# A change to a kernel

A Trainium2 kernel in Tile for eight cores. Each change is traced through the code before it is run; then its result is given, and at the end why.

## The inputs

From the reference program:

~~~python
kernel_name = 'mk_prb_d1_jaxref_r2_9d93a5'
~~~

The reference program's inputs, by name, type and shape, before any split over the cores:

~~~text
L0_attn_x: bfloat16 [2, 4096, 512]
L0_attn_A_ssm: bfloat16 [512, 16]
L0_attn_B_ssm: bfloat16 [512, 16]
L0_attn_C_ssm: bfloat16 [512, 16]
L0_attn_D_ssm: bfloat16 [512]
L0_attn_scale1: bfloat16 [512]
L0_attn_scale2: bfloat16 [512]
L0_attn_w1: bfloat16 [512, 2048]
L0_attn_b1: bfloat16 [2048]
L0_attn_w2: bfloat16 [2048, 512]
L0_attn_b2: bfloat16 [512]
L0_ffn_w_gate: bfloat16 [1408, 512]
L0_ffn_w_up: bfloat16 [1408, 512]
L0_ffn_w_down: bfloat16 [512, 1408]
~~~

## The kernel

This version passes the check below.

~~~python
import ml_dtypes
import numpy as np
import concourse.bass as bass
from concourse import mybir
from concourse.libnrt import (
    PhysicalAddress,
    get_dma_mask_from_physical,
    logical_to_physical_core_id,
)
BF = mybir.dt.bfloat16
F32 = mybir.dt.float32
U16 = mybir.dt.uint16
ALU = mybir.AluOpType
AF = mybir.ActivationFunctionType
AX = mybir.AxisListType.X
ET = mybir.EngineType
ALL = [list(range(8))]
def input_shard_spec():
    all8 = ("core_a", "core_b", "hbm")
    return {
        "L0_attn_x": ("core_a", ("core_b", "hbm"), None),
        "L0_attn_A_ssm": (all8, None),
        "L0_attn_B_ssm": (all8, None),
        "L0_attn_C_ssm": (all8, None),
        "L0_attn_D_ssm": (all8,),
        "L0_attn_scale1": (all8,),
        "L0_ffn_w_gate": ("core_a", ("core_b", "hbm")),
        "L0_ffn_w_up": ("core_a", ("core_b", "hbm")),
        "L0_ffn_w_down": (all8, None),
    }
def _consts():
    eye = np.eye(128, dtype=np.float32)
    mats = np.zeros((128, 128 + 128 + 8 + 512), np.float32)
    mats[:, 0:128] = eye
    mats[:, 128:256] = eye[::-1]
    for p in range(128):
        mats[p, 256 + p // 16] = 1.0
        for m in range(8):
            mats[p, 264 + m * 64:264 + (m + 1) * 64] = 1.0 if m == p // 16 else 0.0
    f = np.zeros((128, 20 + 128 + 129 + 128), np.float32)
    f[:, 0] = -np.arange(128)
    f[:, 2:4] = -1.0 / 512
    f[:, 4:6] = 1.0 / 512
    f[:, 6:8] = 1e-5
    f[:, 8:10] = 1e-6
    f[:, 10:14] = -0.5
    f[:, 14] = -1.0
    f[:, 15] = 1.0
    dt = np.exp(np.linspace(np.log(0.001), np.log(0.1), 16)).astype(np.float32)
    f[:, 20:148] = np.tile(dt, 8)[None]
    f[:, 148:277] = -np.arange(129, dtype=np.float32)[None]
    f[:, 277:405] = eye
    return mats.astype(ml_dtypes.bfloat16), f
def kernel(tc, ins, outs):
    nc = tc.nc
    full = lambda t: t[tuple(slice(None) for _ in t.shape)]
    ins = {k: full(v) for k, v in ins.items()}
    outs = [full(o) for o in outs]
    V, S, G, PE = nc.vector, nc.scalar, nc.gpsimd, nc.tensor
    x_d = ins["L0_attn_x"][0]
    out = outs[0].rearrange("b s d -> (b s) d")
    mats_np, f_np = _consts()
    mats_d = nc.inline_tensor(mats_np)
    f_d = nc.inline_tensor(f_np)
    kr_d = nc.dram_tensor("kr_d", [256, 64], BF)
    PIECES = [(c, 0, 512) for c in range(7)] + [(7, 0, 256), (7, 256, 256)]
    lands = [nc.dram_tensor(f"land{i}", [8, 128, n], BF) for i, (_, _, n) in enumerate(PIECES)]
    from contextlib import ExitStack
    with ExitStack() as es:
        P = es.enter_context(tc.sbuf_pool(name="main", bufs=1))
        ps = es.enter_context(tc.psum_pool(name="ps", bufs=1))
        es.enter_context(tc.manual_schedule(engines={ET.PE, ET.DVE, ET.Activation, ET.Pool, ET.SP}))
        def psum(tag, shape, dt=F32):
            bufs = {"gu": 4, "tp": 2, "mm": 2}[tag]
            return ps.tile(shape, dt, tag=tag, name=tag, bufs=bufs)
        def T(shape, dt=BF, name=None, tag=None, bufs=1):
            return P.tile(shape, dt, name=name, tag=tag or name, bufs=bufs)
        TT, TS = V.tensor_tensor, V.tensor_scalar
        GT = G.tensor_tensor
        act = S.activation
        NB = (24, 20)
        wraw = T([128, 11, 128], name="wraw", tag="w1")
        def load_w(n0, n1, engs):
            for a, k in enumerate(("w_gate", "w_up")):
                engs[a].dma_start(out=wraw[a * 64:(a + 1) * 64, n0:n1], in_=ins[f"L0_ffn_{k}"].rearrange("(n p) h -> p n h", p=64)[:, n0:n1])
        load_w(0, 6, (nc.sync, nc.scalar))
        xs = T([128, 8, 512], name="xs")
        xv = x_d.rearrange("(c p) d -> p c d", p=128)
        cm = T([128, mats_np.shape[1]], name="cm")
        cf = T([128, f_np.shape[1]], F32, name="cf")
        nc.sync.dma_start(out=xs[:, 0:2], in_=xv[:, 0:2])
        nc.sync.dma_start(out=cf[:], in_=f_d[:, :])
        load_w(6, 11, (nc.sync, nc.sync))
        nc.sync.dma_start(out=cm[:], in_=mats_d[:, :])
        nc.sync.dma_start(out=xs[:, 2:4], in_=xv[:, 2:4])
        nc.sync.dma_start(out=xs[:, 4:8], in_=xv[:, 4:8])
        ident, flip, mask8 = cm[:, 0:128], cm[:, 128:256], cm[:, 256:264]
        maskx = cm[:, 264:776]
        negj = cf[:, 0:1]
        cneg, c512, ceps, ceps6, chalf = (cf[:, 2 * i:2 * i + 2] for i in range(1, 6))
        cm1, c1 = cf[:, 14:15], cf[:, 15:16]
        dtr = cf[:, 20:148]
        iota, idf = cf[:, 148:277], cf[:, 277:405]
        abc = T([8, 3, 128], name="abc")
        for i, k in enumerate("ABC"):
            G.dma_start(out=abc[:, i], in_=ins[f"L0_attn_{k}_ssm"].rearrange("(g m) n -> g (m n)", m=8))
        s1g = T([8, 8], name="s1g")
        G.dma_start(out=s1g[:], in_=ins["L0_attn_scale1"].rearrange("(g m) -> g m", m=8))
        ds = T([1, 2, 64], name="ds")
        G.dma_start(out=ds[:, 0], in_=ins["L0_attn_D_ssm"].unsqueeze(0))
        G.dma_start(out=ds[:, 1], in_=ins["L0_attn_scale1"].unsqueeze(0))
        wgu_t = T([128, 11264], name="wgu", tag="wgu")
        wgu = [wgu_t[:, 0:8 * 768].rearrange("p (r f) -> p r f", r=8), wgu_t[:, 8 * 768:11264].rearrange("p (r f) -> p r f", r=8)]
        ur = T([128, 8, 512], name="ur", tag="ur")
        ucols = ur[:].rearrange("p r (c m) -> p m (r c)", m=64)
        yr = T([128, 8, 512], name="yr")
        x1v = lambda c: yr[:, :, c * 64:(c + 1) * 64]
        wd = T([128, 8, 704], name="wd")
        xnp = T([128, 8, 4, 16, 8], name="xnp")
        xqT = T([128, 4, 1024], name="xqT")
        us = T([128, 8, 8, 64], name="us", tag="us")
        vp = T([128, 8, 8, 128], name="vp", tag="big1")
        D0 = T([128, 8, 2, 32], F32, name="D0", tag="hT7")
        kr = T([128, 2, 64], name="kr")
        si = T([128, 8, 2, 32], name="si")
        def scales(amax, np_, n, tag, bufs=1):
            s = T([128, n], name=f"s_{tag}", bufs=bufs)
            r = T([128, n], name=f"r_{tag}", bufs=bufs)
            TS(s[0:np_], amax, 1.0 / 6.0, 1e-12, op0=ALU.mult, op1=ALU.max)
            yield
            with nc.allow_low_precision("block scale reciprocal"):
                V.reciprocal(r[0:np_], s[0:np_])
                yield
            return s, r
        def scales_to(s, r, amax):
            TS(s, amax, 1.0 / 6.0, 1e-12, op0=ALU.mult, op1=ALU.max)
            yield
            with nc.allow_low_precision("block scale reciprocal"):
                V.reciprocal(r, s)
                yield
        def round4(xr, m):
            TS(m.bitcast(U16), xr.bitcast(U16), 0x7FFF, None, op0=ALU.bitwise_and)
            yield
            TS(m, m, 64.0, 96.0, op0=ALU.mult, op1=ALU.max)
            yield
            TT(xr, xr, m, op=ALU.add)
            yield
            TT(xr, xr, m, op=ALU.subtract)
            yield
        def gather(i, dst, src):
            inc = cc.remote_dma_broadcast_einops(dst, src, remote_sem=cc.sems[i], repeat="R p f -> S p R f")
            cc.wait_inc(cc.sems[i], inc, acquire=[dst])
        def exchange(i, dst, src):
            inc = cc.remote_dma_broadcast_einops(dst, src, remote_sem=cc.sems[i], rearrange="R p S f -> S p R f")
            cc.wait_inc(cc.sems[i], inc, acquire=[dst])
        def run(*gens):
            live, vals = list(enumerate(gens)), [None] * len(gens)
            while live:
                nxt = []
                for i, g in live:
                    try:
                        next(g)
                        nxt.append((i, g))
                    except StopIteration as e:
                        vals[i] = e.value
                live = nxt
            return vals[0] if len(vals) == 1 else vals
        def w_quant(u, eng):
            c = NB[u] // 4
            raw = wraw[:, 6 * u:6 * u + c].rearrange("p n (b j) -> p (n b) j", j=16)
            wam = T([128, 48], F32, name="wam", bufs=2)
            V.tensor_reduce(wam[:, 0:8 * c], raw, axis=AX, op=ALU.max, apply_absolute_value=True)
            yield
            s, r = yield from scales(wam[:, 0:8 * c], 128, 8 * c, f"w{u}")
            e = c * 128
            wx = T([128, 768], name="wx", tag="sc0", bufs=2)
            wm = T([128, 768], name="wm", tag="sc1", bufs=2)
            wq = T([128, 768], name="wq", tag="sc2", bufs=2)
            TT(wx[:, 0:e].rearrange("p (b j) -> p b j", j=16), raw, r[:].unsqueeze(2).broadcast_to([128, 8 * c, 16]), op=ALU.mult)
            yield
            yield from round4(wx[:, 0:e], wm[:, 0:e])
            eng.tensor_tensor(wq[:, 0:e].rearrange("p (c j b) -> p c b j", b=8, j=16), wx[:, 0:e].rearrange("p (c b j) -> p c b j", b=8, j=16), s[:].rearrange("p (c b) -> p c b", b=8).unsqueeze(3).broadcast_to([128, c, 8, 16]), op=ALU.mult)
            yield
            return wq
        def w_send(u, wq, xr=None):
            c = NB[u] // 4
            wT = T([128, 2, 16, NB[u]], name="wT", tag=("hT3", "hT2")[u])
            tp = psum("tp", [128, c, 2, 64], BF)
            for n in range(c):
                PE.transpose(tp[:, n].rearrange("p a q -> p (a q)"), wq[:, n * 128:(n + 1) * 128], ident)
            if xr:
                x_tr(xr)
            for a in range(2):
                S.copy(wT[:, a].rearrange("p j (n b) -> p n b j", b=4), tp[:, :, a].rearrange("p n (b j) -> p n b j", b=4))
            gather(u, wgu[u], wT[:].rearrange("p a j b -> p (a j b)"))
        nm = T([128, 8], F32, name="nm")
        vs = T([128, 8], F32, name="vs")
        rstd = T([128, 8], F32, name="rstd")
        kk = T([128, 8], F32, name="kk")
        nb = T([128, 8], F32, name="nb")
        def ln_sum(g, ks=(0, 1)):
            for c in (2 * g + k for k in ks):
                junk = T([128, 512], name="junk", bufs=1)
                act(junk[:], xs[:, c], AF.Identity, scale=-1.0 / 512, accum_out=nm[:, c:c + 1])
        def ln_sq(g):
            for c in (2 * g, 2 * g + 1):
                junk = T([128, 512], name="junk", bufs=1)
                act(junk[:], xs[:, c], AF.Square, bias=nm[:, c:c + 1], accum_out=vs[:, c:c + 1])
            q = slice(2 * g, 2 * g + 2)
            GT(vs[:, q], vs[:, q], c512, op=ALU.mult)
            GT(rstd[:, q], vs[:, q], ceps, op=ALU.add)
            GT(rstd[:, q], rstd[:, q], chalf, op=ALU.pow)
            GT(nb[:, q], nm[:, q], rstd[:, q], op=ALU.mult)
        fks = {}
        def ln_k(g):
            q = slice(2 * g, 2 * g + 2)
            GT(kk[:, q], rstd[:, q], rstd[:, q], op=ALU.mult)
            GT(kk[:, q], kk[:, q], vs[:, q], op=ALU.mult)
            GT(kk[:, q], kk[:, q], ceps6, op=ALU.add)
            GT(kk[:, q], kk[:, q], chalf, op=ALU.pow)
            for c in (2 * g, 2 * g + 1):
                fks[c] = T([128, 128], name="fk", bufs=4)
                GT(fks[c][:], flip, kk[:, c:c + 1].broadcast_to([128, 128]), op=ALU.mult)
        def ln_xn(g, ks=(0, 1)):
            for c in (2 * g + k for k in ks):
                act(xnp[:, c], xs[:, c].rearrange("p (k b j) -> p k j b", b=8, j=16), AF.Identity, bias=nb[:, c:c + 1], scale=rstd[:, c:c + 1])
        xn_nat = lambda c: xnp[:, c].rearrange("p k j b -> p k b j")
        def flips(g, ks=(0, 1)):
            for c in (2 * g + k for k in ks):
                fp = psum("mm", [128, 512])
                PE.matmul(fp[:], fks[c][:], xnp[:, c].rearrange("p k j b -> p (k j b)"), start=True, stop=True)
                S.copy(us[:, :, c, :].rearrange("p (k s) (b j) -> p k s b j", s=2, j=16), fp[:].rearrange("p (k j s b) -> p k s b j", k=4, j=16, s=2))
        def x_quant(c, n):
            cs = slice(c, c + n)
            xam = T([128, 64], F32, name="xam", bufs=2)
            s, r = T([128, 64], name="s_x", bufs=2), T([128, 64], name="r_x", bufs=2)
            m = n * 32
            V.tensor_reduce(xam[:, 0:m].rearrange("p (k b) -> p k b", b=8), xnp[:, cs].rearrange("p c k j b -> p (c k) b j"), axis=AX, op=ALU.max, apply_absolute_value=True)
            yield
            yield from scales_to(s[:, 0:m], r[:, 0:m], xam[:, 0:m])
            xr = T([128, 1024], name="xr", tag="sc0", bufs=2)
            xm = T([128, 1024], name="xm", tag="sc1", bufs=2)
            e = n * 512
            xrv = xr[:, 0:e].rearrange("p (k j b) -> p k j b", j=16, b=8)
            bc = lambda t: t[:, 0:m].rearrange("p (k b) -> p k b", b=8).unsqueeze(2).broadcast_to([128, n * 4, 16, 8])
            TT(xrv, xnp[:, cs].rearrange("p c k j b -> p (c k) j b"), bc(r), op=ALU.mult)
            yield
            yield from round4(xr[:, 0:e], xm[:, 0:e])
            TT(xrv, xrv, bc(s), op=ALU.mult)
            yield
            return c, n, xr
        def x_tr(cnx):
            c, n, xr = cnx
            tp = psum("tp", [128, n, 4, 128], BF)
            for i in range(4 * n):
                PE.transpose(tp[:, i // 4, i % 4], xr[:, i * 128:(i + 1) * 128], ident)
            S.copy(xqT[:, :, c * 128:(c + n) * 128].rearrange("p k (c t) -> p c k t", c=n), tp[:])
        ea = T([8, 128], F32, name="ea", tag="o", bufs=2)
        ac = T([8, 2, 128], F32, name="ac")
        om = T([8, 128], F32, name="om")
        rea = T([8, 128], F32, name="rea", tag="o", bufs=2)
        arow = T([128, 2, 8], F32, name="arow")
        dA128 = T([128, 8], F32, name="dA128")
        mc = T([128, 8, 8], name="mc")
        dsum = T([1, 64], name="dsum")
        ek = T([128, 8, 130], name="ek", tag="hT5")
        toep = T([128, 128, 64], name="toep", tag="big0")
        def par_a():
            act(ea[:], abc[:, 0], AF.Exp)
            act(rea[:], abc[:, 0], AF.Exp, scale=-1.0)
            GT(ac[:, 0], ea[:], dtr[0:8], op=ALU.mult)
        def par_a2():
            act(om[:], ac[:, 0], AF.Exp, scale=-1.0)
            GT(rea[:], rea[:], abc[:, 1], op=ALU.mult)
            GT(rea[:], rea[:], abc[:, 2], op=ALU.mult)
            GT(rea[:].rearrange("g (m n) -> g m n", n=16), rea[:].rearrange("g (m n) -> g m n", n=16), s1g[:].unsqueeze(2).broadcast_to([8, 8, 16]), op=ALU.mult)
            GT(om[:], om[:], rea[:], op=ALU.mult)
        def par_a3():
            GT(ac[:, 1], rea[:], om[:], op=ALU.subtract)
            GT(dsum[:], ds[:, 0], ds[:, 1], op=ALU.mult)
        def par_b():
            arow_p = psum("mm", [128, 2, 8])
            for i in range(2):
                PE.transpose(arow_p[:, i], ac[:, i], idf[0:8, 0:8])
            S.copy(arow[:], arow_p[:])
            act(dA128[:], arow[:, 0], AF.Exp, scale=-128.0)
        def par_p():
            prod = T([128, 8, 129], F32, name="prod", tag="big0")
            GT(prod[:], iota.unsqueeze(1).broadcast_to([128, 8, 129]), arow[:, 0].unsqueeze(2).broadcast_to([128, 8, 129]), op=ALU.mult)
            GT(mc[:], mask8.unsqueeze(1).broadcast_to([128, 8, 8]), arow[:, 1].unsqueeze(2).broadcast_to([128, 8, 8]), op=ALU.mult)
            return prod
        def par_e(prod):
            act(ek[:, :, 0:129], prod[:], AF.Exp)
        def par_k():
            kp = psum("mm", [128, 64])
            for g in range(8):
                PE.matmul(kp[:, 8 * g:8 * g + 8], ek[:, g, 0:128], mc[:, g], start=(g == 0), stop=False)
            PE.matmul(kp[:], ident[0:1, :], dsum[:], start=False, stop=True)
            S.copy(kr[:, 0], kp[:])
            S.dma_start(out=kr_d[127:255, :], in_=kr[:, 0])
        def par_t():
            S.dma_start(out=toep[:].rearrange("p i m -> p (i m)"), in_=bass.AP(kr_d[:, :].tensor, 0, [[64, 128], [1, 8192]]))
        def par_c():
            vt = psum("tp", [128, 8, 128], BF)
            for g in range(8):
                PE.transpose(vt[:, g], ek[:, g, 0:128], ident)
            vpa = vp[:]
            vdiag = bass.AP(vpa.tensor, vpa.offset, [list(vpa.ap[0]), [1024, 8], [144, 8], [1, 16]])
            S.copy(vdiag, vt[:].rearrange("p g (m n) -> p g m n", n=16))
            G.tensor_copy(D0[:, :, :, 1:32], dA128[:].unsqueeze(2).unsqueeze(3).broadcast_to([128, 8, 2, 31]))
        so = T([128, 512], F32, name="so", tag="hT6")
        sm = T([128, 8, 8, 64], name="sm", tag="big1")
        def states():
            zp = psum("mm", [128, 8, 64])
            for g in range(8):
                for m in range(8):
                    PE.matmul(zp[:, g], vp[:, g, m], ucols[:, 8 * g + m], start=(g == 0 and m == 0), stop=(g == 7 and m == 7))
            V.tensor_tensor_scan(so[:], D0[:].rearrange("p a b c -> p (a b c)"), zp[:].rearrange("p a b -> p (a b)"), 0.0, op0=ALU.mult, op1=ALU.add)
            sov = so[:].rearrange("p (g b c) -> p g b c", g=8, b=2)
            for b in range(2):
                TT(si[:, :, b, 1:32], sov[:, :, b, 0:31], arow[:, 1].unsqueeze(2).broadcast_to([128, 8, 31]), op=ALU.mult)
            for g in range(8):
                TT(sm[:, g], si[:, g].rearrange("p b c -> p (b c)").unsqueeze(1).broadcast_to([128, 8, 64]), maskx.rearrange("p (m c) -> p m c", m=8), op=ALU.mult)
        def apply(ys, gs):
            ysv = ys[:].rearrange("p s c m -> p m (s c)")
            for g in gs:
                yp = psum(("mm", "gu")[g % 2], [128, 8, 64])
                for m in range(8):
                    PE.matmul(yp[:, m], toep[:, :, 8 * g + m], ucols[:, 8 * g + m], start=(m == 0), stop=False)
                PE.matmul(yp[:].rearrange("p m c -> p (m c)"), ek[:, g, 1:129], sm[:, g].rearrange("p m c -> p (m c)"), start=False, stop=True)
                S.copy(ysv[:, 8 * g:8 * g + 8], yp[:])
        def wd_quant():
            raw = wdraw[:].rearrange("p (b j) -> p b j", j=16)
            dam = T([128, 44], F32, name="dam")
            V.tensor_reduce(dam[:], raw, axis=AX, op=ALU.max, apply_absolute_value=True)
            yield
            s, r = yield from scales(dam[:], 128, 44, "d")
            dx = T([128, 704], name="dx", tag="sc0", bufs=2)
            dm = T([128, 704], name="dm", tag="sc1", bufs=2)
            dh = T([128, 704], name="dq", tag="sc2", bufs=2)
            TT(dx[:].rearrange("p (b j) -> p b j", j=16), raw, r[:].unsqueeze(2).broadcast_to([128, 44, 16]), op=ALU.mult)
            yield
            yield from round4(dx[:], dm[:])
            TT(dh[:].rearrange("p (j b) -> p b j", j=16), dx[:].rearrange("p (b j) -> p b j", j=16), s[:].unsqueeze(2).broadcast_to([128, 44, 16]), op=ALU.mult)
            yield
            return dh
        def wd_send(dq):
            wdT = T([128, 11, 64], name="wdT", tag="hT1")
            tp = psum("tp", [128, 11, 64], BF)
            for i in range(5):
                PE.transpose(tp[:, 2 * i:2 * i + 2].rearrange("p h r -> p (h r)"), dq[:, i * 128:(i + 1) * 128], ident)
            for h in range(2):
                hp = slice(64 * h, 64 * h + 64)
                PE.transpose(tp[hp, 10], dq[hp, 640:704], ident[hp, hp])
            S.copy(wdT[:], tp[:])
            gather(4, wd[:], wdT[:].rearrange("p a b -> p (a b)"))
        hs, hTs = {}, {}
        def gate_up(c, u, eng, *fill):
            if c not in hs:
                hs[c] = T([128, 1408], name="h", bufs=7)
            h = hs[c]
            for half in range(2):
                n = NB[u] * 16
                gp = psum("gu", [128, n])
                up = psum("gu", [128, n])
                for a, pt in enumerate((gp, up)):
                    for k in range(4):
                        PE.matmul(pt[:], xqT[:, k, c * 128:(c + 1) * 128], wgu[u][:, half * 4 + k, a * n:(a + 1) * n], start=(k == 0), stop=(k == 3))
                sg = T([128, 384], name="sg", bufs=5)
                act(sg[:, 0:n], gp[:], AF.Silu)
                ub = T([128, 384], name="ub", bufs=5)
                S.copy(ub[:, 0:n], up[:])
                hb = h[:].rearrange("p (f j b) -> p f j b", f=2, j=16)[:, half, :, 24 * u:24 * u + NB[u]]
                jb = lambda t: t[:, 0:n].rearrange("p (j b) -> p j b", j=16)
                eng.tensor_tensor(hb, jb(sg), jb(ub), op=ALU.mult)
                if half < len(fill) and fill[half]:
                    fill[half]()
        def h_quant(c, eng=None):
            h = hs[c]
            hm = T([128, 1408], name="hm", tag="sc1", bufs=2)
            am = T([128, 88], F32, name="am", bufs=2)
            V.tensor_reduce(am[:], h[:].rearrange("p (q j b) -> p q b j", q=2, j=16), axis=AX, op=ALU.max, apply_absolute_value=True)
            yield
            s, r = yield from scales(am[:], 128, 88, "h", bufs=2)
            hv = h[:].rearrange("p (q j b) -> p q j b", q=2, j=16)
            bc = lambda t: t[:].rearrange("p (q b) -> p q b", q=2).unsqueeze(2).broadcast_to([128, 2, 16, 44])
            TT(hv, hv, bc(r), op=ALU.mult)
            yield
            yield from round4(h[:], hm[:])
            (eng or G).tensor_tensor(hv, hv, bc(s), op=ALU.mult)
            yield
        def h_tr(c):
            h = hs[c]
            hT = hTs[c] = T([128, 11, 128], name=f"hT{c}")
            for lo, n in ((0, 6), (6, 5)):
                tp = psum("tp", [128, n, 128], BF)
                for i in range(n):
                    q, f = (lo + i) // 2, (lo + i) % 2
                    if lo + i < 10:
                        PE.transpose(tp[:, i], h[:, f * 704 + q * 128:f * 704 + q * 128 + 128], ident)
                    else:
                        for f in range(2):
                            PE.transpose(tp[64 * f:64 * f + 64, i], h[:, f * 704 + 640:f * 704 + 704], ident)
                S.copy(hT[:, lo:lo + n], tp[:])
        ss = T([128, 8], F32, name="ss")
        r2 = T([128, 8], F32, name="r2")
        def a_x1(hf):
            for c in range(4 * hf, 4 * hf + 4):
                yv = x1v(c).rearrange("p (k r) (b j) -> p k r b j", r=2, j=16)
                TT(yv, xnp[:, c].rearrange("p k j (r b) -> p k r b j", r=2), yv, op=ALU.add)
        def a_sq(c):
            junk = T([128, 512], name="junk")
            act(junk[:].rearrange("p (r m) -> p r m", r=8), x1v(c), AF.Square, accum_out=ss[:, c:c + 1])
        def a_r2(hf):
            sl = slice(4 * hf, 4 * hf + 4)
            GT(r2[:, sl], ss[:, sl], cf[:, 4:5].broadcast_to([128, 4]), op=ALU.mult)
            GT(r2[:, sl], r2[:, sl], cf[:, 8:9].broadcast_to([128, 4]), op=ALU.add)
            GT(r2[:, sl], r2[:, sl], cf[:, 10:14], op=ALU.pow)
        def a_h2(hf):
            h2s = []
            for c in range(4 * hf, 4 * hf + 4):
                h2 = T([128, 512], name="h2", tag=("sc0", "sc2")[c % 2], bufs=2)
                h2s.append(h2)
                TS(h2[:].rearrange("p (r m) -> p r m", r=8), x1v(c), r2[:, c:c + 1], None, op0=ALU.mult)
            return h2s
        def a_tr(hf, h2s, ks=range(4)):
            for k in ks:
                tp = psum("tp", [128, 4, 128], BF)
                for i in range(4):
                    PE.transpose(tp[:, i], h2s[i][:, k * 128:(k + 1) * 128], ident)
                act(h2T[:, k, hf * 512:(hf + 1) * 512], tp[:].rearrange("p i t -> p (i t)"), AF.Copy, scale=bs[:, 16 + k:17 + k])
        def a_res(c):
            rv = res[:, c].rearrange("p (r m) -> p r m", r=8)
            GT(res[:, c], xs[:, c], b2b[:], op=ALU.add)
            GT(rv, rv, x1v(c), op=ALU.add)
        gTs = {}
        def mm1(hf, fs):
            for f in fs:
                pt = psum("gu", [128, 512])
                for k in range(4):
                    PE.matmul(pt[:], w1[:, k, f * 128:(f + 1) * 128], h2T[:, k, hf * 512:(hf + 1) * 512], start=(k == 0), stop=(k == 3))
                act(gTs[hf][:, f], pt[:], AF.Gelu, bias=bs[:, f:f + 1])
        def outp(c, piece, lo, n):
            cs = slice(lo, lo + n)
            pt = psum("mm", [128, n])
            for f in range(16):
                PE.matmul(pt[:], gTs[c // 4][:, f, (c % 4) * 128:(c % 4 + 1) * 128], w2[:, f, cs], start=(f == 0), stop=False)
            for i in range(11):
                PE.matmul(pt[:], hTs[c][:, i], wd[:].rearrange("p r (i m) -> p i r m", m=64)[:, i, lo // 64:(lo + n) // 64], start=False, stop=(i == 10))
            o = T([128, n], name="o", bufs=2)
            TT(o[:], pt[:], res[:, c, cs], op=ALU.add)
            for arm in tc.SwitchCoreId([ET.Pool, ET.SP], n=128):
                rank = arm.logical % 8
                node = arm.node_id_4 & 1
                phys = lambda k: logical_to_physical_core_id(arm.logical - rank + k, node, trn_type="TRN2")
                if rank:
                    root = phys(0)
                    pa = PhysicalAddress.from_phys(root)
                    cc.remote_dma(lands[piece][rank, :, :], o[:], remote_sem=cc.sems[5 + piece], pid=pa.pnc, routing_id=pa.rid, dma_engine_mask=get_dma_mask_from_physical(arm.pa.phys, root))
                else:
                    if piece == 0:
                        cc.wait_entry_barrier(synchronizes=[l[:, :, :] for l in lands])
                    tot = sum(bin(get_dma_mask_from_physical(phys(k), arm.pa.phys)).count("1") for k in range(1, 8))
                    cc.wait_inc(cc.sems[5 + piece], tot, acquire=[lands[piece][:, :, :]])
                    nc.sync.dma_start(out=out[c * 128:(c + 1) * 128, cs], in_=o[:])
                    if n == 512:
                        ov = out.rearrange("(r c q p) d -> c q r (p d)", r=8, c=8, q=16)[c]
                        lv = lands[piece][1:8, :, :].rearrange("r (q p) d -> q r (p d)", q=16)
                    else:
                        ov = out[:, cs].rearrange("(r c p) d -> c p r d", r=8, c=8)[c]
                        lv = lands[piece][1:8, :, :].rearrange("r p d -> p r d")
                    nc.sync.dma_start(out=ov[:, 1:8], in_=lv)
        cc = es.enter_context(tc.collective(replica_groups=ALL, shared_outs=[wgu[0], wgu[1], ur[:], yr[:], wd[:], *[l[:, :, :] for l in lands]], sems=14))
        vpz = vp[:].rearrange("p a b c -> p (a b c)").bitcast(mybir.dt.uint32)
        def warm(n):
            for _ in range(n):
                pt = psum("mm", [128, 512])
                PE.matmul(pt[:], ident, xs[:, 0], start=True, stop=True)
        G.memset(kr[:, 1], 0.0)
        nc.sync.dma_start(out=kr_d[0:127, :], in_=kr[0:127, 1])
        wdraw = T([128, 704], name="wdraw", tag="hT4")
        for h in range(2):
            nc.sync.dma_start(out=wdraw[64 * h:64 * h + 64, :], in_=ins["L0_ffn_w_down"][:, 704 * h:704 * h + 704])
        par_a()
        ln_sum(0)
        par_a2()
        ln_sq(0)
        ln_sum(1)
        wq0 = run(w_quant(0, V))
        ln_xn(0)
        par_a3()
        par_b()
        w_send(0, wq0)
        prod = par_p()
        ln_sq(1)
        ln_sum(2, (0,))
        par_e(prod)
        act(T([1, 1], name="one")[:], negj[0:1], AF.Silu)
        G.memset(D0[:], 0.0)
        G.memset(si[:], 0.0)
        G.memset(vpz, 0)
        ln_xn(1, (0,))
        warm(15)
        wq1, xr = run(w_quant(1, V), x_quant(0, 1))
        ln_sum(2, (1,))
        w_send(1, wq1, xr)
        ln_xn(1, (1,))
        xr1 = run(x_quant(1, 1))
        xr23 = run(x_quant(2, 2))
        gate_up(0, 0, G, lambda: x_tr(xr1), lambda: ln_sq(2))
        ln_k(0)
        par_k()
        gate_up(1, 0, G, lambda: ln_xn(2, (0,)), lambda: ln_xn(2, (1,)))
        flips(0)
        gate_up(0, 1, G, lambda: ln_sum(3, (0,)), lambda: ln_sum(3, (1,)))
        par_t()
        gate_up(1, 1, G, None, lambda: ln_sq(3))
        x_tr(xr23)
        xr45 = run(x_quant(4, 2))
        gate_up(2, 0, G, None, lambda: ln_xn(3, (0,)))
        ln_k(1)
        gate_up(2, 1, G, lambda: ln_xn(3, (1,)))
        flips(1)
        ln_k(2)
        xr67 = run(x_quant(6, 2))
        gate_up(3, 0, G, lambda: flips(2, (0,)))
        ln_k(3)
        flips(2, (1,))
        x_tr(xr45)
        gate_up(3, 1, G, lambda: flips(3, (0,)), lambda: flips(3, (1,)))
        exchange(2, ur[:], us[:].rearrange("p s c m -> p s (c m)"))
        run(h_quant(0, G))
        par_c()
        dq = run(wd_quant())
        vec20 = T([20, 128], name="vec20")
        S.dma_start(out=vec20[0:16, :], in_=ins["L0_attn_b1"].rearrange("(f p) -> f p", p=128))
        S.dma_start(out=vec20[16:20, :], in_=ins["L0_attn_scale2"].rearrange("(f p) -> f p", p=128))
        b2b = T([128, 512], name="b2b")
        S.dma_start(out=b2b[:], in_=ins["L0_attn_b2"].unsqueeze(0).broadcast_to([128, 512]))
        bs = T([128, 20], F32, name="bs")
        gate_up(4, 0, G)
        x_tr(xr67)
        states()
        h_tr(0)
        w1 = T([128, 4, 2048], name="w1")
        S.dma_start(out=w1[:], in_=ins["L0_attn_w1"].rearrange("(k p) f -> p k f", p=128))
        gate_up(4, 1, G)
        ys = T([128, 8, 8, 64], name="ys", tag="us")
        apply(ys, range(8))
        exchange(3, yr[:], ys[:].rearrange("p s c m -> p s (c m)"))
        wd_send(dq)
        vp20 = psum("tp", [128, 20], BF)
        PE.transpose(vp20[:], vec20[:], ident[0:20, 0:20])
        S.copy(bs[:], vp20[:])
        run(h_quant(1, V))
        gate_up(5, 0, G)
        gate_up(5, 1, G)
        a_x1(0)
        h2T = T([128, 4, 1024], name="h2T", tag="ur")
        res = xs
        gate_up(6, 0, G, lambda: a_sq(0), lambda: a_sq(1))
        a_x1(1)
        h_tr(1)
        gate_up(6, 1, G, lambda: a_sq(2), lambda: a_sq(3))
        a_r2(0)
        h2s = a_h2(0)
        gate_up(7, 0, G, lambda: a_sq(4), lambda: a_sq(5))
        a_tr(0, h2s)
        gate_up(7, 1, G, lambda: a_sq(6), lambda: a_sq(7))
        a_r2(1)
        run(h_quant(2, V))
        w2 = T([128, 16, 512], name="w2", tag="wgu")
        nc.sync.dma_start(out=w2[:], in_=ins["L0_attn_w2"].rearrange("(f p) d -> p f d", p=128))
        gTs[0] = T([128, 16, 512], name="gT0", tag="big0")
        gTs[1] = T([128, 16, 512], name="gT1", tag="big1")
        mm1(0, range(6))
        h_tr(2)
        run(h_quant(3))
        h2s = a_h2(1)
        a_res(0)
        mm1(0, range(6, 10))
        a_tr(1, h2s, (0, 1))
        mm1(0, range(10, 13))
        a_tr(1, h2s, (2, 3))
        mm1(0, range(13, 16))
        h_tr(3)
        run(h_quant(4))
        a_res(1)
        mm1(1, range(0, 6))
        h_tr(4)
        run(h_quant(5))
        a_res(2)
        mm1(1, range(6, 13))
        h_tr(5)
        run(h_quant(6))
        a_res(3)
        mm1(1, range(13, 16))
        run(h_quant(7))
        for i, p in enumerate(PIECES):
            if i == 0:
                for c in range(4, 8):
                    a_res(c)
            outp(p[0], i, p[1], p[2])
            if i < 2:
                h_tr(6 + i)
~~~

## The check

Each version is built for the chip and then run in the instruction-level simulator with its race detector on. The run must end, and the outputs must be finite and agree with the reference within bounds. A version can fail by a data race, a semaphore race, a deadlock, NaN or inf, wrong values, a read of memory that it has not written, or a refusal by the build. The simulator fills memory that was never written with NaN and refuses most reads of bytes that still belong to an earlier tile. Tile gives a tile its slot at its first write; tiles of one tag take their slots in the order in which the code first writes them, while other ready work may be reordered; a deadlock over slots is found when the kernel is built. The race detector takes semaphore waits and drains, with what follows from them, as order. Queue order serves between TensorE's matmuls and transposes, except in the row-tile case below; on another engine it does not order a compute instruction's write after an earlier compute instruction's read, whatever the distance. It also counts as data races, when nothing orders them, two engines on one PSUM bank and 32-partition quadrant, reads included; two matmuls from different row tiles of one tiling mode into one bank and quadrant; and two Pool instructions in which different Q7 cores both read or both write the same 16 partitions, the cores being counted from each operand's start partition. A wait on an engine's compute instruction covers its earlier compute instructions. Most reads of SBUF or PSUM bytes last written under another tensor's name are refused, padding included.

## Change 1, to the kernel above

~~~diff
--- before.py
+++ after.py
@@ -202,10 +202,12 @@
             for c in (2 * g + k for k in ks):
                 junk = T([128, 512], name="junk", bufs=1)
                 act(junk[:], xs[:, c], AF.Identity, scale=-1.0 / 512, accum_out=nm[:, c:c + 1])
-        def ln_sq(g):
-            for c in (2 * g, 2 * g + 1):
+        def ln_sq(g, ks=(0, 1)):
+            for c in (2 * g + k for k in ks):
                 junk = T([128, 512], name="junk", bufs=1)
                 act(junk[:], xs[:, c], AF.Square, bias=nm[:, c:c + 1], accum_out=vs[:, c:c + 1])
+            if 1 not in ks:
+                return
             q = slice(2 * g, 2 * g + 2)
             GT(vs[:, q], vs[:, q], c512, op=ALU.mult)
             GT(rstd[:, q], vs[:, q], ceps, op=ALU.add)
@@ -225,11 +227,11 @@
             for c in (2 * g + k for k in ks):
                 act(xnp[:, c], xs[:, c].rearrange("p (k b j) -> p k j b", b=8, j=16), AF.Identity, bias=nb[:, c:c + 1], scale=rstd[:, c:c + 1])
         xn_nat = lambda c: xnp[:, c].rearrange("p k j b -> p k b j")
-        def flips(g, ks=(0, 1)):
+        def flips(g, ks=(0, 1), copy=S.copy):
             for c in (2 * g + k for k in ks):
                 fp = psum("mm", [128, 512])
                 PE.matmul(fp[:], fks[c][:], xnp[:, c].rearrange("p k j b -> p (k j b)"), start=True, stop=True)
-                S.copy(us[:, :, c, :].rearrange("p (k s) (b j) -> p k s b j", s=2, j=16), fp[:].rearrange("p (k j s b) -> p k s b j", k=4, j=16, s=2))
+                copy(us[:, :, c, :].rearrange("p (k s) (b j) -> p k s b j", s=2, j=16), fp[:].rearrange("p (k j s b) -> p k s b j", k=4, j=16, s=2))
         def x_quant(c, n):
             cs = slice(c, c + n)
             xam = T([128, 64], F32, name="xam", bufs=2)
@@ -507,31 +509,31 @@
         ln_xn(1, (1,))
         xr1 = run(x_quant(1, 1))
         xr23 = run(x_quant(2, 2))
+        dq = run(wd_quant())
+        vcopy = V.tensor_copy
+        ln_k(0)
         gate_up(0, 0, G, lambda: x_tr(xr1), lambda: ln_sq(2))
-        ln_k(0)
         par_k()
-        gate_up(1, 0, G, lambda: ln_xn(2, (0,)), lambda: ln_xn(2, (1,)))
-        flips(0)
-        gate_up(0, 1, G, lambda: ln_sum(3, (0,)), lambda: ln_sum(3, (1,)))
+        gate_up(1, 0, G, lambda: flips(0, (0,)), lambda: flips(0, (1,)))
         par_t()
-        gate_up(1, 1, G, None, lambda: ln_sq(3))
-        x_tr(xr23)
+        ln_k(1)
+        gate_up(0, 1, G, lambda: ln_xn(2, (0,)), lambda: ln_xn(2, (1,)))
         xr45 = run(x_quant(4, 2))
-        gate_up(2, 0, G, None, lambda: ln_xn(3, (0,)))
-        ln_k(1)
-        gate_up(2, 1, G, lambda: ln_xn(3, (1,)))
-        flips(1)
+        gate_up(1, 1, G, lambda: x_tr(xr23), lambda: ln_sum(3, (0,)))
         ln_k(2)
+        gate_up(2, 0, G, lambda: ln_sum(3, (1,)), lambda: ln_sq(3, (0,)))
+        gate_up(2, 1, G, lambda: ln_sq(3, (1,)), lambda: flips(1, (0,)))
+        flips(1, (1,), vcopy)
+        ln_k(3)
+        gate_up(3, 0, G, lambda: flips(2, (0,)), lambda: ln_xn(3, (0,)))
+        flips(2, (1,), vcopy)
+        gate_up(3, 1, G, lambda: ln_xn(3, (1,)), lambda: x_tr(xr45))
+        flips(3, (0,))
+        flips(3, (1,), vcopy)
         xr67 = run(x_quant(6, 2))
-        gate_up(3, 0, G, lambda: flips(2, (0,)))
-        ln_k(3)
-        flips(2, (1,))
-        x_tr(xr45)
-        gate_up(3, 1, G, lambda: flips(3, (0,)), lambda: flips(3, (1,)))
         exchange(2, ur[:], us[:].rearrange("p s c m -> p s (c m)"))
         run(h_quant(0, G))
         par_c()
-        dq = run(wd_quant())
         vec20 = T([20, 128], name="vec20")
         S.dma_start(out=vec20[0:16, :], in_=ins["L0_attn_b1"].rearrange("(f p) -> f p", p=128))
         S.dma_start(out=vec20[16:20, :], in_=ins["L0_attn_scale2"].rearrange("(f p) -> f p", p=128))
~~~

### Trace

1. Hunks in order.
 - `ln_sq` gains `ks` and returns before the Pool arithmetic unless 1 is in `ks`. It touches `junk`, `vs`, `rstd`, `nb`.
 - `flips` gains `copy=S.copy`. It touches PSUM tag `mm` (2 banks) and `us`.
 - `run(wd_quant())` moves up to directly after `xr23`. Tags `sc0`, `sc1`, `sc2` (2 slots each); it reads `wdraw` (tag `hT4`).
 - `ln_k(0..3)`, `flips`, `ln_xn(2/3)`, `ln_sum(3)`, `ln_sq(3)`, `x_tr(xr23)`, `x_tr(xr45)`, `xr45`, `xr67` and `par_t` change place. `flips(1..3, (1,))` copy with `V.tensor_copy`.
 - The old `dq` line after `par_c()` goes.

2. `ln_sq` split. `ln_sq(3, (0,))`: c = 6, one Square into `vs[:, 6:7]`, then return. `ln_sq(3, (1,))`: c = 7, then q = 6:8 on Pool, with both columns written. `ln_sq(2)` has the default `ks`, so c = 4, 5 and q = 4:6. The biases `nm[:, 6]` and `nm[:, 7]` come from `ln_sum(3, (0,))` in `gate_up(1, 1)` and `ln_sum(3, (1,))` in half 0 of `gate_up(2, 0)`. `ln_sq(3, (0,))` is in half 1 of that call, and `(1,)` in half 0 of `gate_up(2, 1)`. Every producer precedes its reader in the code.

3. `ln_xn` and `x_quant`. `ln_xn(2)` is in `gate_up(0, 1)`, after `ln_sq(2)` in `gate_up(0, 0)`, so `nb[:, 4:6]` exists. `xr45` follows it and reads `xnp[:, 4:6]`. `ln_xn(3, (0,))` is half 1 of `gate_up(3, 0)`, and `(1,)` is half 0 of `gate_up(3, 1)`; `xr67` follows both. `xqT` columns: `gate_up(1, 0)` needs `x_tr(xr1)` (half 0 of `gate_up(0, 0)`); `gate_up(2, 0)` needs `x_tr(xr23)` (half 0 of `gate_up(1, 1)`); `gate_up(4, 0)` needs `x_tr(xr45)` (half 1 of `gate_up(3, 1)`). Chunks 6 and 7 keep `x_tr(xr67)` before `states()`. No column is read unwritten.

4. `fk`, `bufs=4`. `ln_k(0)` and `ln_k(1)` fill slots 0-3. `ln_k(2)` needs two back: `flips(0, (0,))` and `(1,)` sit in `gate_up(1, 0)`, earlier. `ln_k(3)` needs those of chunks 2 and 3: `flips(1, (0,))` in `gate_up(2, 1)` and `flips(1, (1,), vcopy)` on the line after it, both before `ln_k(3)`. Inputs: `ln_k(2)` reads `rstd[:, 4:6]` after `ln_sq(2)`, and `ln_k(3)` reads 6:8 after `ln_sq(3, (1,))`. The tag has no forward dependency.

5. `wd_quant` and tag `sc0`. The order of first writes up to `xr67` is `wx`(0), `wx`(1), `xr`(0), `xr1`, `xr23`, `dx`, `xr45`, `xr67`. When `dx` is written, `xr1` and `xr23` hold both slots, and the reader that frees `xr1`, `lambda: x_tr(xr1)`, now stands later in the code. Does that close a cycle? DVE stops at the `TT(dx...)` until TensorE has transposed `xr1`. Ahead of those transposes on TensorE are `w_send(1, wq1, xr)` (its `wq1` and `xr` are earlier DVE work) and half 0 of `gate_up(0, 0)`.

6. That half needs `xqT` columns 0-127 (copied by ScalarE from `xr`), `wgu[0]` (gather 0, whose source comes from `wq0`), and two of four `gu` banks. The `tp` bank needs older `tp` copies on ScalarE, whose queue holds `ln_xn(1, (1,))`, Silu and copies. Pool holds `ln_k(0)` and the `h` multiply. None of these takes a value from `dx` or later DVE work. The remote cores run the same order, and gathers 0 and 1 are issued earlier. TensorE therefore reaches `x_tr(xr1)`, the slot is freed and DVE goes on. The wait reaches forward in the code but no cycle forms, provided that each engine keeps its own order.

7. `sc0` afterwards. `dx` ends with the DVE multiply into `dh`. `xr45` takes the slot of `dx`, or in a strict rotation that of `xr23`, freed by `x_tr(xr23)` in `gate_up(1, 1)`. TensorE work before that is `gate_up(0, 0)`, `par_k`, `gate_up(1, 0)` with `flips(0)`, `gate_up(0, 1)` and half 0 of `gate_up(1, 1)`. The copies of `flips(0)` are ScalarE's, so no DVE instruction behind `xr45` is needed. `xr67` finds `xr23` and `xr45` both transposed. Either way it advances.

8. `sc1`: `dm` follows `xm` of `xr1` and `xr23`, which only DVE uses. `sc2`: the order is `wq0`, `wq1`, `dq`; `wq0` was consumed by `w_send(0, wq0)` much earlier. `dq` then lives until `wd_send(dq)`, and the first `h2` of tag `sc2` comes after that. `wdraw` is filled by two sync DMAs before `par_a()`, and `hT4` is reused only in `h_tr(4)`.

9. `V.tensor_copy` from `mm`. The source is fp32 PSUM, a single tensor input; the output is bf16 SBUF, so no narrow PSUM write arises. Source steps over (k, s, b, j) are 128, 4, 1, 8; s and b merge to 8 of step 1, leaving three free dims. Output steps 1024, 512, 16, 1 merge to two. `a_x1` already runs this shape on VectorE. The argument order, output then input, matches `S.copy`.

10. Order of those copies. Each `mm` tile is one 2 KiB bank (512 × 4 bytes), and the tags take 4 + 2 + 2 = 8 banks. The Trainium skill's page on PSUM has a collision whenever two engines are in one bank and quadrant; VectorE reads the chunk-3 tile while ScalarE or TensorE use other tiles' banks, and the slot's next matmul waits for the tile's release. `us[:, :, c, :]` is a separate column block per chunk, and `exchange(2, ...)` reads the tile after both writers through its dependencies.

11. DVE order with the copies: `xr45`, chunk 3, chunk 5, chunk 7, `xr67`. The chunk-3 matmul follows `gate_up(2, 1)` on TensorE, whose inputs are `xr23` and wgu. Chunks 5 and 7 need ScalarE's `xnp` and Pool's `fk`. `x_tr(xr45)` reads a finished `xr45`. All of these point backward.

12. `par_t` moves up but stays after `par_k`, so `kr_d` is written before the `toep` load; `prod`, the former holder of `big0`, was last read in `par_e`. The moved Pool instructions all start at partition 0 of 128-partition tiles, which pairs each core with its own 16 partitions.

13. Weighing. The riskiest new access is the write of `dx` into a slot whose last reader stands later in the code. It closes on `gate_up(0, 0, G, lambda: x_tr(xr1), ...)`, which needs nothing from the stalled DVE. What remains is the builder's handling of such a forward wait. The values are unchanged by the reordering. The forecast is a pass, with a slot deadlock as the alternative.

Verdict before the run: it passes the check (chance of passing: 80 in 100).

### Result

The version passed the check.

## Why change 1 passed

A near version read memory that it had not written, or went out of bounds:

~~~text
concourse.bass_interp.WorkerFailure: Worker process crashed during simulation: 1 (exit code 1), 3 (exit code 1), 4 (exit code 1), 5 (exit code 1), 6 (exit code 1), 7 (exit code 1), 8 (exit code 1)
Worker 1 raised RuntimeError: Attempt to read data for sbuf tensor xnp_130 (id: 17) accessed memory that's uninitialized
(The other workers' errors are in this exception's `raised`, and on stderr.)
~~~

From that version to this one:

~~~diff
--- before.py
+++ after.py
@@ -511,5 +511,4 @@
         xr23 = run(x_quant(2, 2))
         dq = run(wd_quant())
-        xr45 = run(x_quant(4, 2))
         vcopy = V.tensor_copy
         ln_k(0)
@@ -520,4 +519,5 @@
         ln_k(1)
         gate_up(0, 1, G, lambda: ln_xn(2, (0,)), lambda: ln_xn(2, (1,)))
+        xr45 = run(x_quant(4, 2))
         gate_up(1, 1, G, lambda: x_tr(xr23), lambda: ln_sum(3, (0,)))
         ln_k(2)
~~~

The place that could most easily have broken is the moved `xr45 = run(x_quant(4, 2))`. Its `V.tensor_reduce` reads `xnp[:, 4:6]`, and only `ln_xn(2, (0,))` and `ln_xn(2, (1,))` write those columns. In this version both are fills of `gate_up(0, 1, G, lambda: ln_xn(2, (0,)), lambda: ln_xn(2, (1,)))`, and `xr45` stands on the next line, so the reads are traced after the writes and wait for ScalarE.

The near version had `xr45` directly after `dq = run(wd_quant())`, before that call. Its reduction was traced when columns 4 and 5 had no writer, so no dependency could exist, and the simulator stopped with `xnp_130` uninitialized. The message names the tensor but not the reader; the two versions differ only in where `xr45` stands, and the first read of `xnp` in that call is this reduction.

The deciding rule comes from the code and the message: dependencies run from accesses already traced, so a read placed before its write in the code gets old or unwritten bytes.

The slots hold too: `dx` in tag `sc0` needs `xr1` transposed by `lambda: x_tr(xr1)`, whose inputs need nothing from the stalled VectorE work.

On a chip. No chip run of this version is shown, and a pass in the simulator leaves that open.

The trace in hindsight. Step 3 decided it: `ln_xn(2)` in `gate_up(0, 1)`, and "`xr45` follows it and reads `xnp[:, 4:6]`", which is exactly what the near version lacked. Step 13 ranked the `dx` slot as riskiest; the pass settles its doubt about the builder's handling of that forward wait for this build.

Step 12 holds: the moved Pool work, in `ln_k`, `ln_sq` and the `h` multiply of `gate_up`, is all on 128-partition operands that start at partition 0. On recount, steps 4, 5 and 9 agree: four `fk` slots, eight first writes of `sc0` up to `xr67`, three free source dimensions.

To carry over. When calls are moved within a hand-ordered schedule, check for each moved reader that every writer of its exact columns still stands earlier in the code, fills inside other calls included.
